# A change to a kernel

A Trainium2 kernel in raw Bass. Each change is traced through the code before it is run; then its result is given, and at the end why.

## The inputs

From the reference program:

~~~python
kernel_name = 'mk_perceiver_d4_seqx_r8_7ef273'
~~~

The reference program's inputs, by name, type and shape:

~~~text
x: float32 [64, 32, 128]
ctx_1024: float32 [64, 257, 128]
L0_xattn_W1: float32 [128, 128]
L0_xattn_b1: float32 [128]
L0_xattn_W2: float32 [128, 128]
L0_xattn_b2: float32 [128]
L0_xattn_gamma: float32 [128]
L0_xattn_beta: float32 [128]
L0_attn_A_log: float32 [128, 16]
L0_attn_D_param: float32 [128]
L0_attn_W_delta: float32 [128, 128]
L0_attn_b_delta: float32 [128]
L0_attn_W_B: float32 [128, 16]
L0_attn_W_C: float32 [128, 16]
L0_attn_W_router: float32 [128, 4]
L0_attn_Wg: float32 [4, 128, 256]
L0_attn_Wu: float32 [4, 128, 256]
L0_attn_Wd: float32 [4, 256, 128]
L0_attn_wn_exp: float32 [4, 256]
L0_attn_norm_w: float32 [128]
L0_ffn_router_w: float32 [128, 4]
L0_ffn_router_b: float32 [4]
L0_ffn_wq: float32 [4, 128, 128]
L0_ffn_bq: float32 [4, 128]
L0_ffn_wk: float32 [4, 128, 128]
L0_ffn_bk: float32 [4, 128]
L0_ffn_wv: float32 [4, 128, 128]
L0_ffn_bv: float32 [4, 128]
L0_ffn_wo: float32 [4, 128, 128]
L0_ffn_bo: float32 [4, 128]
L1_xattn_edge_index: int32 [2, 16]
L1_xattn_Wq: float32 [128, 128]
L1_xattn_bq: float32 [128]
L1_xattn_Wk: float32 [128, 128]
L1_xattn_bk: float32 [128]
L1_xattn_Wv: float32 [128, 128]
L1_xattn_bv: float32 [128]
L1_attn_w_q: float32 [128, 128]
L1_attn_w_k: float32 [128, 128]
L1_attn_w_v: float32 [128, 128]
L1_attn_w_o: float32 [128, 128]
L1_ffn_w12: float32 [8, 256, 128]
L1_ffn_w3: float32 [8, 128, 128]
L1_ffn_shared_w1: float32 [512, 128]
L1_ffn_shared_w2: float32 [512, 128]
L1_ffn_shared_w3: float32 [128, 512]
L1_ffn_router_w: float32 [8, 128]
L1_ffn_expert_bias: float32 [8]
L2_xattn_hW: float32 [128, 128]
L2_xattn_hb: float32 [128]
L2_xattn_cW: float32 [128, 128]
L2_xattn_cb: float32 [128]
L2_xattn_qW: float32 [128, 128]
L2_xattn_qb: float32 [128]
L2_xattn_kW: float32 [128, 128]
L2_xattn_kb: float32 [128]
L2_xattn_vW: float32 [128, 128]
L2_xattn_vb: float32 [128]
L2_xattn_oW: float32 [128, 128]
L2_xattn_ob: float32 [128]
L2_attn_wq: float32 [128, 128]
L2_attn_bq: float32 [128]
L2_attn_wk: float32 [128, 128]
L2_attn_bk: float32 [128]
L2_attn_wv: float32 [128, 128]
L2_attn_bv: float32 [128]
L2_attn_wo: float32 [128, 128]
L2_attn_bo: float32 [128]
L2_ffn_gate_w: float32 [16, 128]
L2_ffn_w1: float32 [16, 128, 512]
L2_ffn_w2: float32 [16, 512, 128]
L3_xattn_ln1_g: float32 [128]
L3_xattn_ln1_b: float32 [128]
L3_xattn_ln2_g: float32 [128]
L3_xattn_ln2_b: float32 [128]
L3_xattn_Wq: float32 [128, 1024]
L3_xattn_Wkv: float32 [128, 2048]
L3_xattn_Wo: float32 [1024, 128]
L3_attn_w_qkvw: float32 [128, 512]
L3_attn_w_out: float32 [128, 128]
L3_ffn_ln1_g: float32 [128]
L3_ffn_ln1_b: float32 [128]
L3_ffn_ln2_g: float32 [128]
L3_ffn_ln2_b: float32 [128]
L3_ffn_Wq: float32 [128, 128]
L3_ffn_Wk: float32 [128, 128]
L3_ffn_Wv: float32 [128, 128]
L3_ffn_Wo: float32 [128, 128]
L3_ffn_Wg: float32 [128, 8]
L3_ffn_W1: float32 [8, 128, 512]
L3_ffn_b1: float32 [8, 512]
L3_ffn_W2: float32 [8, 512, 128]
L3_ffn_b2: float32 [8, 128]
~~~

## The kernel

This version passes the check below. Parts that the changes do not touch are left out, as marked.

~~~python
from contextlib import ExitStack
import numpy as np
import concourse.bass as bass
from concourse import mybir
F32 = mybir.dt.float32
BF16 = mybir.dt.bfloat16
I32 = mybir.dt.int32
ALU = mybir.AluOpType
ACT = mybir.ActivationFunctionType
AXX = mybir.AxisListType.X
P = 128
NB, S, D = 64, 32, 128
NTOK = NB * S
NT = NTOK // P
# ... lines 15 to 17 left out
U = 257
UA = U - 1
# ... lines 20 to 30 left out
class Tally:
    def __init__(self, nc, stack):
        self.nc, self.stack, self.sems, self.at = nc, stack, {}, {}
        self.dry = True
# ... lines 35 to 53 left out
    layer, _, work = name.partition("_")
    work = work if len(layer) <= 2 else name
    return KIND.get(work, work)
class View:
    def __init__(self, tally, engine):
        self.tally, self.engine, self.count, self.seen, self.n = tally, engine, {}, {}, 0
    def done(self, name, key, by=1):
        t, sem = self.tally, f"{self.engine}_{work_of(name)}"
        self.count[sem] = self.count.get(sem, 0) + by
        assert not t.dry or (name, key) not in t.at, (name, key)
        t.at[name, key] = sem, self.count[sem]
        return t.sem(sem), by
    def step(self):
        self.n += 1
        return self.done(f"{self.engine}_step", self.n)
    def prev(self):
        return f"{self.engine}_step", self.n
    def due(self, *events):
        out = {}
        for event in events:
            if event is None:
                continue
            name, key = event
            if any(isinstance(k, int) and k < 0 for k in (key if isinstance(key, tuple) else (key,))):
                continue
            sem, value = ("any", 1) if self.tally.dry else self.tally.at[event]
            if value > max(self.seen.get(sem, 0), out.get(sem, 0)):
                out[sem] = value
        if self.tally.dry:
            return []
        self.seen.update(out)
        return [(self.tally.sem(sem), value) for sem, value in out.items()]
class Region:
    def __init__(self, arena, lo, hi):
        self.arena, self.at, self.hi = arena, lo, hi
    def take(self, *shape, parts=P):
        n = int(np.prod(shape))
        lo = self.at
        self.at += n
        assert self.at <= self.hi, ("region full", self.at, self.hi)
        ap = self.arena[0:parts, lo:lo + n]
        if len(shape) == 2:
            ap = ap.rearrange("p (a b) -> p a b", a=shape[0])
        if len(shape) == 3:
            ap = ap.rearrange("p (a b c) -> p a b c", a=shape[0], b=shape[1])
        return ap
# ... lines 100 to 123 left out
    return sum(w for _, w in pack)
# ... lines 125 to 142 left out
class Ground:
    def __init__(self, nc, stack, t):
        self.nc, self.t = nc, t
        self.arena = arena = stack.enter_context(nc.sbuf_tensor("arena", [P, ARENA], F32))
        self.PS = stack.enter_context(nc.psum_tensor("PS", [P, 8, 512], F32))
        keep = Region(arena, 0, 7200)
        self.X, self.XN = keep.take(NT, D), keep.take(NT, D)
        self.XT = keep.take(NTOK)
        self.small = keep.take(NT, 8)
        self.const_words = keep.take(width(CONST_PACK))
        self.C = columns(CONST_PACK, self.const_words)
        self.LATE_LO = keep.hi
        self.MID_LO = self.LATE_LO + width(LATE_PACK)
        self.MID_HI = self.MID_LO + width(MID_PACK)
        self.W0_LO = ARENA - width(L0_PACK)
        self.X0_WORDS = sum(n for name, n in L0_PACK if name.startswith("x0_"))
        self.w0_words = arena[:, self.W0_LO:ARENA]
        self.mid_words = arena[:, self.MID_LO:self.MID_HI]
        self.late_words = arena[:, self.LATE_LO:self.MID_LO]
        self.W = {**columns(L0_PACK, self.w0_words), **columns(MID_PACK, self.mid_words),
                  **columns(LATE_PACK, self.late_words)}
# ... lines 164 to 172 left out
def norm_stats_dve(e, T, tag, q, src, eps, small, ready=None, twice=False, by_act=False):
# ... lines 174 to 201 left out
def norm_apply_dve(e, T, tag, q, dst, src, small, gamma=None, beta=None, twice=False):
# ... lines 203 to 224 left out
def norm_dve(e, T, tag, dst, src, eps, small, ready=None, gamma=None, beta=None, twice=False):
# ... lines 226 to 237 left out
def norm_pool(e, T, g, tag, small, twice=False, qs=range(NQ)):
# ... lines 239 to 242 left out
    norm_pool(e, T, g, tag, small, qs=(q,))
# ... lines 244 to 247 left out
def norm_apply_act(e, T, tag, q, x, small):
    for w in T.due(("norm_shift", (tag, q))):
        e.wait_ge(*w)
    for t in range(4 * q, 4 * q + 4):
        i = e.activation(x[:, t, :], x[:, t, :], ACT.Identity, scale=small[:, t, 7:8], bias=small[:, t, 1:2])
# ... lines 253 to 261 left out
def warm_pe(e, g, b, n):
    for _ in range(n):
        e.matmul(g.PS[:, b, :], g.C["ident"], g.const_words[:, 0:512], start=True, stop=True)
def idle_pe(e, T, g, free, b, n):
    for w in T.due(free[b]):
        e.wait_ge(*w)
    warm_pe(e, g, b, n)
def cols_pe(e, T, g, tag, src, free, banks, ready=None, warm=(0, 0, 0, 0), qs=range(NQ)):
    for q in qs:
# ... lines 271 to 273 left out
        warm_pe(e, g, b, warm[q])
        for w in T.due(*(ready(q) if ready else [("normed", (tag, q))])):
            e.wait_ge(*w)
        for j in range(4):
            i = e.transpose(g.PS[:, b, P * j:P * j + P], src[:, 4 * q + j, :], g.C["ident"])
# ... lines 279 to 287 left out
def cols_act(e, T, g, tag, dst, banks, by_position=False, qs=range(0, NQ, 2)):
    for q in qs:
# ... lines 290 to 292 left out
        e.copy(o, i).then_inc(*T.done("cols_act", (tag, q)))
def cols_dve(e, T, g, tag, dst, banks, by_position=False, qs=range(1, NQ, 2)):
# ... lines 295 to 299 left out
def lin_pe(e, T, g, tag, w_, src, free, banks, ready, qs=range(NQ)):
# ... lines 301 to 307 left out
def lin_act(e, T, g, tag, dst, banks, bias=None, qs=range(0, NQ, 2)):
    n = dst.shape[0]
    for q in qs:
# ... lines 311 to 313 left out
        if bias is None:
            e.copy(o, i).then_inc(*T.done("lin_act", (tag, q)))
        else:
            e.activation(o, i, ACT.Identity, bias=bias).then_inc(*T.done("lin_act", (tag, q)))
def lin_dve(e, T, g, tag, dst, banks, bias=None, qs=range(1, NQ, 2)):
    n = dst.shape[0]
    for q in qs:
# ... lines 321 to 323 left out
        if bias is None:
            e.tensor_copy(o, i).then_inc(*T.done("lin_dve", (tag, q)))
        else:
            e.tensor_scalar(o, i, bias, None, ALU.add).then_inc(*T.done("lin_dve", (tag, q)))
# ... lines 328 to 336 left out
def shift_pe(e, T, g, tag, src, column, b, free, ready):
# ... lines 338 to 343 left out
    free[b] = ("shift", tag)
def shift_dve(e, T, g, tag, dst, b, scale):
    for w in T.due(("shift_out", tag)):
        e.wait_ge(*w)
    e.tensor_scalar(dst, g.PS[:, b, 0:NT], scale, None, ALU.mult).then_inc(*T.done("shift", tag))
def soft_dve(e, T, tag, x, n, small):
    wide = [P, NT, n]
    e.tensor_reduce(small, x, AXX, ALU.max).then_inc(*T.step())
# ... lines 352 to 356 left out
    e.tensor_reduce(small, x, AXX, ALU.add).then_inc(*T.step())
# ... lines 358 to 365 left out
def soft_act(e, T, tag, x):
    for w in T.due(("soft_less", tag)):
        e.wait_ge(*w)
    e.activation(x, x, ACT.Exp).then_inc(*T.done("soft_exp", tag))
def pick_dve(e, T, g, sel, v, rows, n, k, room):
# ... lines 371 to 375 left out
    for i in range(k):
        for w in T.due(T.prev()):
            e.wait_ge(*w)
        e.tensor_reduce(top, v, AXX, ALU.max).then_inc(*T.step())
# ... lines 380 to 387 left out
        e.tensor_reduce(first, key, AXX, ALU.max).then_inc(*T.step())
# ... lines 389 to 402 left out
def rows_to_x_dve(e, T, g, tag, b, q, bias=None, tmp=None):
# ... lines 404 to 406 left out
    if bias is None:
        e.tensor_tensor(x, ps, x, ALU.add).then_inc(*T.done("rows_read", (tag, q)))
    else:
        e.tensor_tensor(tmp, ps, spread(bias, [P, 4, D], 1), ALU.add).then_inc(*T.done("rows_read", (tag, q)))
# ... lines 411 to 413 left out
class Layer:
    begun, follower = False, None
    unread = 2
# ... lines 417 to 424 left out
        norm_pool(e, T, self.g, self.n, self.g.small, qs=(q,))
    def start_dve(self, e, T, by_position=False):
# ... lines 427 to 432 left out
        cols_dve(e, T, g, self.n, g.XT, range(4), by_position)
    def start_pe(self, e, T, free, fill=None):
        g = self.g
        if self.begun:
            warm_pe(e, g, 0, self.unread)
        fence_before(e, T, self.n)
        warm = (0, 0, 0, 0) if self.begun else WARM
        cols_pe(e, T, g, self.n, g.XN, free, range(4), warm=warm, qs=range(NQ - 1))
        if fill is not None:
            fill()
        cols_pe(e, T, g, self.n, g.XN, free, range(4), warm=warm, qs=(NQ - 1,))
    def start_act(self, e, T, by_position=False):
        fence_before(e, T, self.n)
        cols_act(e, T, self.g, self.n, self.g.XT, range(4), by_position)
    def start_pool(self, e, T):
        fence_before(e, T, self.n)
        for q in (NQ - 1,) if self.begun else range(NQ):
            self.begin_pool(e, T, q)
        for w in T.due(("normed", (self.n, NQ - 1))):
            e.wait_ge(*w)
    def sp(self, e, T):
# ... lines 454 to 465 stand in the diff
        return f"x_context{i % self.NS}", (self.tag, i)
    def keys(self, i, j):
        return self.words[i % self.NS][:, U * j:U * j + U]
    def rows(self, i, j):
        return self.words[i % self.NS][:, self.KEYS + D * j:self.KEYS + D * j + D]
    def last(self, i):
        return self.words[i % self.NS][:, self.KEYS + self.ROWS:]
    def ended(self, i, after):
        q, k = divmod(i - 4 - after, 4)
        return q if k == 0 and 0 <= q < NQ else None
    def sp(self, e, T, tiles):
        for i in tiles:
            for w in T.due(("x_read", (self.tag, i - self.NS))):
                e.wait_ge(*w)
            e.dma_start(self.words[i % self.NS], self.g.t["ctx"][i]).then_inc(*T.done(*self.context(i), 16))
# ... lines 481 to 490 stand in the diff
                k = e.matmul(PS[S * j:S * j + S, b, 0:U], self.qT[:, P * i + S * j:P * i + S * j + S], self.keys(i, j),
                             start=True, stop=True)
# ... lines 493 to 503 stand in the diff
            h, b = i % 2, 6 + i % 2
            for w in T.due(free[b], ("x_pT", (tag, i))):
                e.wait_ge(*w)
            for j in range(BT):
                for k in range(2):
                    m = e.matmul(PS[S * j:S * j + S, b, 0:D], self.pT[h][:, P * k + S * j:P * k + S * j + S],
                                 self.rows(i, 2 * j + k), start=k == 0, stop=k == 1)
# ... lines 511 to 519 stand in the diff
                sums(i - 1)
            if NT <= i:
                idle_pe(e, T, g, free, i % 2, idle(i))
            more(i)
# ... lines 524 to 533 stand in the diff
            if i + 1 < NT:
                exps(i + 1)
# ... lines 536 to 555 stand in the diff
                e.tensor_scalar(st[:, 1:2], st[:, 0:1], -self.scale, None, ALU.mult).then_inc(*T.done("x_negmax", (tag, i)))
                return
            shift = self.shift[:, i:i + 1]
            e.scalar_tensor_tensor(out=st[:, 4:5], in0=st[:, 0:1], scalar=self.scale, in1=shift, op0=ALU.mult,
                                   op1=ALU.add).then_inc(*T.step())
            for w in T.due(T.prev()):
# ... lines 562 to 572 stand in the diff
            if i + 1 < NT:
                maxima(i + 1)
            if 0 <= i - 1 < NT:
                output(i - 1)
            more(i)
class L0Cross(Layer):
    n, STEPS = 0, NT + 9
    STATS_AT, ROOT_AT, ROWS_AT = {19: (0,), 21: (1, 2), 24: (3,)}, {20: (0,), 21: (1, 2)}, {21: (0,), 23: (1, 2)}
    def __init__(self, g):
# ... lines 582 to 588 stand in the diff
        g, t = self.g, self.g.t
        e.dma_start(g.X, t["x"].rearrange("(t p) d -> p t d", p=P)).then_inc(*T.done("in_x", 0, 16))
        e.dma_start(g.const_words, t["const"]).then_inc(*T.done("in_const", 0, 16))
        self.x.sp(e, T, range(4))
        n = g.X0_WORDS
        e.dma_start(g.w0_words[:, 0:n], t["w0"][:, 0:n]).then_inc(*T.done("in_weights", "x0", 16))
        self.x.sp(e, T, range(4, NT))
        e.dma_start(g.w0_words[:, n:], t["w0"][:, n:]).then_inc(*T.done("in_weights", "first", 16))
    def pe(self, e, T):
# ... lines 598 to 601 left out
        def more(i):
            q = self.x.ended(i, 3)
            if q is not None:
                cols_pe(e, T, g, "x0_o", self.O, free, (4,), lambda q: [("x0_z", q)], qs=(q,))
# ... lines 606 to 617 left out
    def act(self, e, T):
# ... lines 619 to 621 left out
        cols_act(e, T, g, 0, g.XT, range(4))
        def more(i):
# ... lines 624 to 627 left out
            if q is not None:
                norm_apply_act(e, T, "x0_o", q, self.O, self.small2)
# ... lines 630 to 633 left out
            if q is not None:
                for w in T.due(("ffn_hidden", (0, q)), ("in_weights", "x0")):
                    e.wait_ge(*w)
                e.activation(self.hT[:, cut(q)], g.PS[:, 5, :], ACT.Relu, bias=g.W["x0_b1"]).then_inc(*T.done("ffn_relu", (0, q)))
        self.x.act(e, T, more, self.STEPS)
    def pool(self, e, T):
# ... lines 640 to 648 left out
        for i in range(self.STEPS):
# ... lines 650 to 658 left out
            if q is not None:
                for w in T.due(("x0_z", q)):
                    e.wait_ge(*w)
                e.tensor_tensor(quarter(self.tmp, q), quarter(self.O, q), spread(g.W["x0_b2"], [P, 4, D], 1),
                                ALU.add).then_inc(*T.done("x0_z_b2", q))
    def dve(self, e, T):
        g, O, tmp = self.g, self.O, self.tmp
# ... lines 666 to 668 left out
        cols_dve(e, T, g, 0, g.XT, range(4))
        def more(i):
# ... lines 671 to 681 left out
            if q is not None:
                o = quarter(O, q)
# ... lines 684 to 686 left out
                norm_stats_dve(e, T, "x0_o", q, O, 1e-6, self.small2, lambda q: [("x0_residual", q)], by_act=True)
            q = self.x.ended(i, 3)
            if q is not None:
                o = quarter(O, q)
# ... lines 691 to 708 left out
class L0Attn(Layer):
    n, SN, E, F, RING = 1, 16, 4, 256, 8
    unread = 5
    YB, BB, CB, GB, UB, DB, MB = 0, 1, 2, 3, 4, 6, 7
    def __init__(self, g):
        self.g = g
        SN, E, RING = self.SN, self.E, self.RING
        room = g.room(1)
# ... lines 717 to 731 left out
        assert S * 10.0 * np.sqrt(D) < 1.0e4
    STATES = NQ * SN
    PREP, EXPERT = 2, 22
    STEPS = 16 * (NQ - 1) + 22 + 4 * 4 + 12
# ... lines 736 to 747 left out
    def last(self, i, after):
        n = self.unit(i, after)
        return n // self.E if n is not None and n % self.E == self.E - 1 else None
    def place(self, n):
        return divmod(n, self.E)
    def pe(self, e, T):
        g, PS, SN, E, F = self.g, self.g.PS, self.SN, self.E, self.F
# ... lines 755 to 758 left out
        def prepare(q, k):
            if k == 0:
                for w in T.due(free[self.MB], cols(1, q)):
                    e.wait_ge(*w)
                e.matmul(PS[0:96, self.MB, :], W["a0_WBC"], g.XT[:, cut(q)], start=True, stop=True).then_inc(*T.done("a0_bc", q))
                free[self.MB] = ("a0_rest", q)
            if k == 2:
                for w in T.due(free[self.DB], cols(1, q)):
                    e.wait_ge(*w)
                e.matmul(PS[:, self.DB, :], W["a0_Wdelta"], g.XT[:, cut(q)], start=True, stop=True).then_inc(*T.done("a0_z", q))
# ... lines 769 to 846 left out
    def act(self, e, T):
        g, PS, SN, E = self.g, self.g.PS, self.SN, self.E
# ... lines 849 to 852 left out
        e.activation(self.negA, g.W["a0_A"], ACT.Exp).then_inc(*T.done("a0_expA", 0))
        def prepare(q, k):
            c, r = cut(q), self.rest[q % 2]
            if k == 0:
                for w in T.due(("a0_bc", q)):
                    e.wait_ge(*w)
                e.copy(parts[0:96, c], PS[0:96, self.MB, :]).then_inc(*T.done("a0_high", q))
            if k == 2:
                for w in T.due(("a0_rest", q)):
                    e.wait_ge(*w)
                e.copy(parts[32:64, c], r[32:64]).then_inc(*T.step())
                e.copy(parts[64:96, c], r[64:96]).then_inc(*T.done("a0_middle", q))
# ... lines 865 to 868 left out
            if k == 4:
                for w in T.due(("a0_soft", ("abs", q))):
                    e.wait_ge(*w)
                e.activation(dab[:, c], dab[:, c], ACT.Exp, scale=-1.0).then_inc(*T.done("a0_soft", ("exp", q)))
                for w in T.due(("a0_low", q)):
                    e.wait_ge(*w)
                e.copy(parts[64:96, c], r[64:96]).then_inc(*T.done("a0_parts", q))
            if k == 5:
                for w in T.due(("a0_soft", ("exp", q))):
                    e.wait_ge(*w)
                e.activation(dab[:, c], dab[:, c], ACT.Ln, bias=1.0).then_inc(*T.done("a0_soft", ("ln", q)))
        def decay(j):
# ... lines 881 to 885 left out
            e.activation(a_view, d_view, ACT.Exp, scale=self.negA[:, s:s + 1]).then_inc(*T.done("a0_decay", j))
# ... lines 887 to 890 left out
        for i in range(self.STEPS):
# ... lines 892 to 898 left out
            if q is not None:
                for w in T.due(("a0_logit", q)):
                    e.wait_ge(*w)
                e.activation(quarter(self.probs, q), quarter(self.probs, q), ACT.Exp).then_inc(*T.done("a0_soft_exp", q))
            q = self.ended(i, 24)
            if q is not None:
                for w in T.due(("a0_yturned", q)):
                    e.wait_ge(*w)
                e.copy(quarter(self.acc, q), four(PS[:, self.DB, :])).then_inc(*T.done("a0_acc", q))
# ... lines 908 to 921 left out
            if n is not None:
# ... lines 923 to 925 left out
                for j in range(4):
                    m = e.activation(self.tmp[n % 2][:, j, :], PS[:, self.DB, D * j:D * j + D], ACT.Copy,
                                     scale=self.gate[:, 4 * q + j:4 * q + j + 1])
# ... lines 929 to 937 left out
    def pool(self, e, T):
# ... lines 939 to 944 left out
        for i in range(self.STEPS):
            j = i - 1
            if 0 <= j < self.STATES:
# ... lines 948 to 950 left out
                e.tensor_tensor(u, u, g.XT[:, self.part(j)], ALU.mult).then_inc(*T.done("a0_u", j))
# ... lines 952 to 973 left out
    def dve(self, e, T):
        g, PS, SN, E, F = self.g, self.g.PS, self.SN, self.E, self.F
# ... lines 976 to 1008 left out
        def route(q, part):
            probs, soft, sel = quarter(self.probs, q), self.soft[:, 4 * q:4 * q + 4], quarter(self.sel, q)
            wide = [P, 4, E]
            if part == 0:
# ... lines 1013 to 1015 left out
                e.tensor_reduce(soft, logits, AXX, ALU.max).then_inc(*T.step())
# ... lines 1017 to 1022 left out
            e.tensor_reduce(soft, probs, AXX, ALU.add).then_inc(*T.step())
# ... lines 1024 to 1043 left out
            e.tensor_reduce(sel, more, AXX, ALU.add).then_inc(*T.step())
# ... lines 1045 to 1049 left out
            e.tensor_reduce(soft, probs, AXX, ALU.add).then_inc(*T.step())
# ... lines 1051 to 1136 left out
class HeadAttention:
    def __init__(self, g, tag, room, qT, kT, ready, xT, wv, scale, OT, *, key_mask=None, block=None, softcap=None,
                 bias_col=None, bias_row=None, repeated=None, keepall=False):
        self.g, self.tag, self.qT, self.kT, self.ready, self.xT = g, tag, qT, kT, ready, xT
        self.wv, self.scale, self.OT, self.key_mask, self.block = wv, scale, OT, key_mask, block
        self.softcap, self.bias_col, self.bias_row, self.repeated = softcap, bias_col, bias_row, repeated
        self.keepall = keepall
        self.kB = [room.take(BT * HG * S) for _ in range(3)]
        if repeated is None:
            self.xR = [room.take(BT * HG * S) for _ in range(3)]
        self.pr = [room.take(H, S) for _ in range(NT if keepall else 3)]
        self.pT = [room.take(NG * P) for _ in range(2)]
        self.vB = [room.take(BT * D) for _ in range(3)]
        self.mx, self.sm = room.take(NT, H), room.take(NT, H)
        self.rest = room
# ... lines 1152 to 1158 left out
        g, PS, at0 = self.g, self.g.PS, self.score_bank(i)
# ... lines 1160 to 1174 left out
        PS, b, x = self.g.PS, 4 + i % 2, self.tile(i)
# ... lines 1176 to 1182 left out
        PS, p = self.g.PS, self.pr[i % len(self.pr)].rearrange("p (g h) k -> p g (h k)", g=NG)
# ... lines 1184 to 1190 left out
        PS = self.g.PS
# ... lines 1192 to 1199 left out
    def pe(self, e, T, free, fill=None):
# ... lines 1201 to 1210 left out
    def dve_less(self, e, T, i):
# ... lines 1212 to 1214 left out
        if self.softcap is None:
# ... lines 1216 to 1218 left out
            e.tensor_reduce(m4, sc, AXX, ALU.max).then_inc(*T.step())
# ... lines 1220 to 1223 left out
        else:
# ... lines 1225 to 1230 left out
            e.tensor_reduce(self.mx[:, i, :], p, AXX, ALU.max).then_inc(*T.step())
# ... lines 1232 to 1250 left out
    def dve(self, e, T, fill=None):
        tag = self.tag
        for i in range(NT + 2):
            if 0 <= i - 1 < NT:
# ... lines 1255 to 1257 left out
                e.tensor_reduce(sm, self.pr[(i - 1) % 3], AXX, ALU.add).then_inc(*T.step())
# ... lines 1259 to 1266 left out
    def act_repeat(self, e, T, i):
# ... lines 1268 to 1272 left out
        e.copy(d4, spread(x3, [P, BT, HG, S], 2)).then_inc(
            *T.done("h_repeated", (self.tag if self.repeated is None else "shared", i)))
    def act_exp(self, e, T, i):
        tag, p = self.tag, self.pr[i % len(self.pr)]
        if self.softcap is not None:
            sc = self.g.PS[:, 0:NG, 0:P].rearrange("p g (h k) -> p g h k", h=HG)
            for n in range(NG):
                for w in T.due(("h_scores", (tag, i)), ("h_turned", (tag, i - 3))):
                    e.wait_ge(*w)
                k = e.activation(p.rearrange("p (g h) k -> p g h k", g=NG)[:, n], sc[:, n], ACT.Tanh,
                                 scale=self.scale / self.softcap)
# ... lines 1284 to 1286 left out
        if self.softcap is None:
            e.activation(p, p, ACT.Exp, scale=self.scale).then_inc(*T.done("h_exp", (tag, i)))
        else:
            e.activation(p, p, ACT.Exp).then_inc(*T.done("h_exp", (tag, i)))
    def act_turned(self, e, T, i):
        for w in T.due(("h_turned", (self.tag, i)), ("h_average", (self.tag, i - 2))):
            e.wait_ge(*w)
        e.copy(self.pT[i % 2], self.g.PS[:, 6, :]).then_inc(*T.done("h_pT", (self.tag, i)))
    def act_out(self, e, T, i):
# ... lines 1296 to 1298 left out
        if self.bias_col is None:
            e.copy(o, ps).then_inc(*T.done("h_out", (self.tag, i)))
        else:
            e.activation(o, ps, ACT.Identity, bias=self.bias_col).then_inc(*T.done("h_out", (self.tag, i)))
    def act(self, e, T, fill=None):
# ... lines 1304 to 1340 left out
class HeadStream:
    BANK = 5
    def __init__(self, g, tag, room, parts, xT, scale, OT, block=None, softcap=None):
        self.g, self.tag, self.parts, self.xT, self.scale, self.OT, self.block = g, tag, parts, xT, scale, OT, block
        self.softcap = softcap
        self.N = len(parts) * NT
        self.kB = [room.take(BT * HG * S) for _ in range(3)]
        self.pr = [room.take(H, S) for _ in range(3)]
        self.pT = [room.take(NG * P) for _ in range(2)]
        self.vB = [room.take(BT * D) for _ in range(3)]
        self.mx = [room.take(H) for _ in range(3)]
        self.rest = [room.take(P) for _ in range(2)]
# ... lines 1353 to 1356 left out
    def done(self, m):
        x, i = divmod(m - 6, NT)
        return (x, i // 4) if i % 4 == 0 and 0 <= x < len(self.parts) else None
    def pe(self, e, T, free, more):
        g, tag, PS = self.g, self.tag, self.g.PS
        def scores(m):
            (qT, kT, ready, keys, wv, mask), i = self.part(m)
            for w in T.due(*free_of(free, 0), ("h_keys", (tag, m)), *ready(i // 4)):
                e.wait_ge(*w)
            for n in range(NG):
                r = slice(S * n, S * n + S)
                for b in range(BT):
                    at = P * i + S * b
                    k = e.matmul(PS[S * b:S * b + S, n, 0:P], qT[r, at:at + S], self.kB[m % 3][r, P * b:P * b + P],
                                 start=True, stop=mask is None)
            for n in range(NG if mask is not None else 0):
                k = e.matmul(PS[:, n, 0:P], self.block, spread(mask(i), [P, HG, S], 1), start=False, stop=True)
            k.then_inc(*T.done("h_scores", (tag, m)))
            for n in range(NG):
                free[n] = ("h_less" if self.softcap is None else "h_tanh"), (tag, m)
# ... lines 1377 to 1418 left out
    def dve(self, e, T, more):
        g, tag, PS = self.g, self.tag, self.g.PS
        def less(m):
# ... lines 1422 to 1425 left out
            e.tensor_reduce(m4, sc, AXX, ALU.max).then_inc(*T.step())
# ... lines 1427 to 1452 left out
    def act(self, e, T, more):
        tag, PS = self.tag, self.g.PS
# ... lines 1455 to 1462 left out
        for m in range(self.N + 3):
            if m < self.N:
                p, scale, before = self.pr[m % 3], self.scale, "h_less"
                if self.softcap is not None:
                    for w in T.due(("h_scores", (tag, m)), ("h_turned", (tag, m - 3))):
                        e.wait_ge(*w)
                    e.activation(p.rearrange("p (g h) k -> p g (h k)", g=NG), PS[:, 0:NG, 0:P], ACT.Tanh,
                                 scale=self.scale / self.softcap).then_inc(*T.done("h_tanh", (tag, m)))
                    scale, before = self.softcap, "h_tanh"
# ... lines 1472 to 1474 left out
                e.activation(p, p, ACT.Exp, scale=scale).then_inc(*T.done("h_exp", (tag, m)))
            if 0 <= m - 1 < self.N and self.softcap is None:
                for w in T.due(("h_turned", (tag, m - 1)), ("h_average", (tag, m - 3))):
                    e.wait_ge(*w)
                e.copy(self.pT[(m - 1) % 2], PS[:, 6, :]).then_inc(*T.done("h_pT", (tag, m - 1)))
            more(m)
    def pool(self, e, T, more, first=None, then=None):
# ... lines 1482 to 1505 left out
class L0Ffn(Layer):
    n, E, unread = 2, 4, 8
    def __init__(self, g):
        self.g = g
        E, W = self.E, g.W
        room = g.room(2)
        self.qT, self.OT = [g.XN.rearrange("p t d -> p (t d)"), room.take(NTOK)], room.take(NTOK)
        self.kT = [room.take(NTOK) for _ in range(2)]
        self.probs, self.soft = room.take(NT, E), room.take(NT)
        self.sel, self.work = room.take(NT, E), room.take(NT, E)
        self.tmp = [room.take(4, D) for _ in range(2)]
        self.diag = [room.take(NT, S // 2).bitcast(BF16) for _ in range(E)]
        self.block = room.take(P // 2).bitcast(BF16)
        late = Region(g.arena, g.LATE_LO, g.MID_LO)
        self.wide, self.bias = room.take(E, D), room.take(E, D)
        self.heads = HeadStream(g, "f0", late, [
            (self.qT[x % 2], self.kT[x % 2], lambda q, x=x: [self.made(0, x, q), ("f0_mask", x)],
             lambda q, x=x: [self.made(1, x, q)], W["f0_wv"][:, self.of(x)], lambda i, x=x: self.diag[x][:, i, :]) for x in range(E)], g.XT, 0.5, self.OT, self.block)
        self.room = Region(g.arena, room.at, room.hi)
# ... lines 1525 to 1654 left out
def bias_pool(e, T, g, n, name, bias):
    for q in range(NQ):
# ... lines 1657 to 1659 left out
        e.tensor_tensor(x, x, spread(bias, [P, 4, D], 1), ALU.add).then_inc(*T.done(name, q))
class L1Cross(Layer):
    n, STEPS = 3, NT + 4
    def __init__(self, g):
        self.g = g
        room = g.room(3)
        self.qT, self.kqT, self.qb = room.take(NTOK), room.take(NTOK), room.take(NT)
        self.O = g.XN
        self.scale = float(D) ** -0.5
        self.x = CrossAttention(g, 3, room, self.kqT, self.scale, self.O, 8, shift=self.qb)
# ... lines 1670 to 1724 left out
class L2Cross(Layer):
    n, STEPS, unread = 6, NT + 6, 3
    def __init__(self, g):
        self.g = g
        room = g.room(6)
        self.hT, self.qT, self.cqT = room.take(NTOK), room.take(NTOK), room.take(NTOK)
        self.qb, self.kc = room.take(NT), room.take(1)
        self.O = g.XN
        self.scale = float(1.0 / np.sqrt(np.float32(D)))
        self.x = CrossAttention(g, 6, room, self.cqT, self.scale, self.O, 7, shift=self.qb)
# ... lines 1735 to 1795 left out
    def dve(self, e, T):
# ... lines 1797 to 1808 left out
        def more(i):
# ... lines 1810 to 1818 left out
            if q is not None:
# ... lines 1820 to 1825 left out
                e.tensor_tensor(self.cqT[:, c], self.cqT[:, c], self.qT[:, c], ALU.add).then_inc(*T.done("x2_sum", q))
# ... lines 1827 to 1836 left out
class GatedExperts:
    def __init__(self, g, tag, room, experts, n_hidden, down, gate):
        self.g, self.tag, self.n_hidden, self.down, self.gate = g, tag, n_hidden, down, gate
        self.places = [(x, q) for x in experts for q in range(NQ)]
        self.hT = [room.take(n_hidden, QW) for _ in range(2)]
        self.tmp = [room.take(4, D) for _ in range(2)]
# ... lines 1843 to 1845 left out
        PS, b, hT, x = self.g.PS, self.bank(n), self.hT[n % 2], self.places[n][0]
# ... lines 1847 to 1869 left out
class L1Attn(Layer):
    n = 4
    KINDS = ("k", "q")
    def __init__(self, g):
        self.g = g
        room = g.room(4)
        self.dst = [room.take(NTOK), room.take(NTOK)]
        self.rows, self.ms = [room.take(NT, D) for _ in range(2)], [room.take(NT, H) for _ in range(2)]
        self.squares = [room.take(4 * H, HD) for _ in range(2)]
        self.OT = room.take(NTOK)
        self.heads = HeadStream(g, 4, room, [(self.dst[1], self.dst[0], lambda q: [cols("a1_q", q)], lambda q: [cols("a1_k", q)],
                                              g.W["a1_wvT"], None)], g.XT, float(1.0 / np.sqrt(np.float32(HD))), self.OT,
                                softcap=50.0)
# ... lines 1883 to 1910 left out
    def act(self, e, T):
        g = self.g
        self.start_act(e, T)
        for n in range(2 * NQ + 1):
            if n < 2 * NQ:
# ... lines 1916 to 1921 left out
                e.copy(quarter(self.rows[n % 2], q), four(ps)).then_inc(*T.done("a1_rows", n))
            if n:
# ... lines 1924 to 1926 left out
                e.activation(mq, mq, ACT.Sqrt, scale=1.0 / HD, bias=g.C["eps_root"]).then_inc(*T.done("a1_sqrt", n - 1))
# ... lines 1928 to 1945 left out
    def dve(self, e, T):
        g = self.g
        self.start_dve(e, T)
        for n in range(2 * NQ + 1):
            if n < 2 * NQ:
# ... lines 1951 to 1953 left out
                e.tensor_reduce(mq, self.squares[n % 2], AXX, ALU.add).then_inc(*T.done("a1_sum", n))
# ... lines 1955 to 1971 left out
class L1Ffn(Layer):
    n, E, HS = 5, 8, 512
    def __init__(self, g):
        self.g = g
        E, HS, W = self.E, self.HS, g.W
        room = g.room(5)
        self.sc, self.sel, self.work = room.take(NT, E), room.take(NT, E), room.take(NT, E)
        self.room = Region(g.arena, room.at, room.hi)
        room.take(600)
        self.sg = [room.take(QW) for _ in range(3)]
        self.routed = GatedExperts(g, "f1_routed", room, range(E), 1, lambda x, f: W["f1_w3T"][:, D * x:D * x + D],
                                   lambda x, q: self.sc[:, 4 * q:4 * q + 4, x])
        self.shared = GatedExperts(g, "f1_shared", room, [E], HS // P, lambda x, f: W["f1_s3T"][:, D * f:D * f + D],
                                   lambda x, q: None)
        self.order, at = [], 0
        for part in (self.routed, self.shared):
            for n in range(len(part.places)):
                self.order.append((part, n, at))
                at += part.n_hidden
# ... lines 1991 to 1995 left out
    def pe(self, e, T):
# ... lines 1997 to 2003 left out
        before = None
        for part, n, at in self.order:
            x, q = part.places[n]
            for f in range(part.n_hidden):
                k = at + f
                b = 2 * (k % 3)
                for b, w_, name, after in zip((b, b + 1), self.weights(x, f), ("f1_gate", "f1_up"), ("f1_silu", "f1_hidden")):
                    for w in T.due(free[b], cols(5, q)):
                        e.wait_ge(*w)
                    e.matmul(g.PS[:, b, :], w_, g.XT[:, cut(q)], start=True, stop=True).then_inc(*T.done(name, k))
# ... lines 2014 to 2030 left out
        e.activation(self.sc, self.sc, ACT.Exp, scale=-1.0).then_inc(*T.done("f1_exp", 0))
# ... lines 2032 to 2037 left out
    def pool(self, e, T):
        self.start_pool(e, T)
        for part, n, at in self.order:
            if part is self.shared and n < NQ:
                last = self.routed.places.index((self.E - 1, part.places[n][1]))
# ... lines 2043 to 2069 left out
        before = None
# ... lines 2071 to 2089 left out
class L2Attn(Layer):
    n = 7
    KEEP = min(S, max(1, int(np.log(S))))
    def __init__(self, g):
        self.g = g
        W = g.W
        room = g.room(7)
        self.qT, self.kT, self.OT = room.take(NTOK), room.take(NTOK), room.take(NTOK)
        self.heads = HeadAttention(g, 7, room, self.qT, self.kT, lambda q: [lin("a2_q", q), lin("a2_k", q)], g.XT, W["a2_wvT"],
                                   float(np.float32(1.0) / np.sqrt(np.float32(HD))), self.OT, bias_row=W["a2_bv"], keepall=True)
        self.best, self.sel = room.take(2 * BT, S), room.take(2 * BT, S)
        self.pick_room = Region(g.arena, room.at, room.hi)
        room.take(1200)
        self.tmp = [room.take(4, D) for _ in range(2)]
# ... lines 2104 to 2112 left out
        for b, src, ready, name, after in ((0, h.mx.rearrange("p t h -> p (t h)"), ("h_less", (7, NT - 1)), "a2_best_turned", "a2_best"),
                                           (1, self.sel.rearrange("p a s -> p (a s)"), ("a2_sel", 0), "a2_sel_turned", "a2_chosen")):
# ... lines 2115 to 2179 left out
class L2Ffn(Layer):
# ... lines 2181 to 2185 left out
    def __init__(self, g):
        self.g = g
        E = self.E
        room = g.room(8)
# ... lines 2190 to 2196 left out
        self.room = Region(g.arena, room.at, room.hi)
# ... lines 2198 to 2200 left out
        self.before = [room.take(NT, E), room.take(NT, E)]
# ... lines 2202 to 2275 left out
        self.after.free = free
# ... lines 2277 to 2339 left out
        before, other = self.before
# ... lines 2341 to 2395 left out
class L3Cross(Layer):
# ... lines 2397 to 2399 left out
    def __init__(self, g):
        self.g = g
        NH, NS, UL, UP = self.NH, self.NS, self.UL, self.UP
        room = Region(g.arena, g.MID_LO, g.MID_HI)
        self.qk, self.vo = room.take(NH, D), room.take(NH, D)
        self.kr = [room.take(BT * 2, D) for _ in range(3)]
        self.last, self.lsq, self.lst = room.take(D, parts=NB), room.take(D, parts=NB), room.take(2, parts=NB)
        self.small, self.st = room.take(NT, 8), room.take(2, 12)
        room = Region(g.arena, ARENA - self.EARLY, ARENA)
        self.kr.append(room.take(BT * 2, D))
        self.kt = [room.take(BT, UL) for _ in range(3)]
        self.lastT, self.kst = room.take(NB), [room.take(BT * 2, 8) for _ in range(2)]
        room = Region(g.arena, g.MID_HI + self.SKIP, ARENA - self.EARLY)
        self.v3 = room.take(NB // 2, D)
        self.qt = [g.W[f"x3_{side}"].rearrange("p (b n) -> p b n", b=BT) for side in ("left", "right")]
        self.pr = room.take(2 * 4 * 2 * UP).rearrange("p (m k u) -> p m k u", m=2, k=4)
        self.pT = [room.take(2, NH * S) for _ in range(3)]
        self.p3 = [room.take(NH * S) for _ in range(2)]
        self.oT = [room.take(NH, P) for _ in range(2)]
# ... lines 2419 to 2469 left out
        W, PS = self.g.W, self.g.PS
# ... lines 2471 to 2523 left out
    def extra(self, e, T, i):
# ... lines 2525 to 2529 left out
        lat, last = g.XT[:, P * i:P * i + P].rearrange("p (b s) -> p b s", s=S), self.lastT[:, BT * i:BT * i + BT].unsqueeze(2)
# ... lines 2531 to 2565 left out
    def pe(self, e, T):
        g, W, PS, NH, NS, UL, free = self.g, self.g.W, self.g.PS, self.NH, self.NS, self.UL, self.free
# ... lines 2568 to 2588 left out
        def scores(n):
            i, j = divmod(n, BT)
            for k in range(4):
                for w in T.due(free[k], ("k3_kT", (i, 1)), ("k3_extra", i), self.query(i, 2), self.query(i, 3)):
                    e.wait_ge(*w)
                m = e.matmul(PS[:, k, 0:UL], self.qt[i % 2][:, j, P * k:P * k + P], self.kt[i % 3][:, j, :], start=True, stop=True)
                if k % 2:
                    m.then_inc(*T.done("k3_scores", (n, k // 2)))
                free[k] = ("k3_exp", (n, k))
# ... lines 2598 to 2669 left out
        g, PS, NS, UL = self.g, self.g.PS, self.NS, self.UL
# ... lines 2671 to 2750 left out
    def dve(self, e, T):
        g, W, PS, NS, UL, UP = self.g, self.g.W, self.g.PS, self.NS, self.UL, self.UP
# ... lines 2753 to 2790 left out
        def normal(n):
            st = self.st[:, n % 2]
# ... lines 2793 to 2845 left out
class L3Attn(Layer):
    n, NP, J, CN = 10, 16, 16, 4
    def __init__(self, g):
        self.g = g
        NP, CN = self.NP, self.CN
        self.JU, self.NU = JU, NU = self.J // 2, 2 * CN
        room = g.room(10)
        self.z = room.take(NP, 4 * D)
        self.z6 = self.z.rearrange("p h (c r j e) -> p c r e j h", c=CN, r=4, e=2)
        self.pa, self.pb, self.ex = ([room.take(JU, NP * NP) for _ in range(2)] for _ in range(3))
        self.vp = [room.take(2, JU * NP * NP) for _ in range(2)]
        self.least, self.total = room.take(2, JU * NP), room.take(2, JU * NP)
        self.o = g.XN.rearrange("p t d -> p (t d)").rearrange("p (c h f) -> p c h f", c=CN, h=NP)
        self.back = [self.z[:, 0:4, P * c:P * c + P] for c in range(CN)]
        self.wide = [P, JU, NP, NP]
# ... lines 2861 to 2864 left out
    def scores(self, u):
        return self.g.PS[:, 4 * (u % 2):4 * (u % 2) + 4, :].rearrange("p b (j n) -> p (b j) n", n=self.NP * self.NP)
# ... lines 2867 to 2884 left out
        g, W, PS, NP, free = self.g, self.g.W, self.g.PS, self.NP, dict.fromkeys(range(8))
# ... lines 2886 to 2931 left out
    def act(self, e, T):
        g, PS = self.g, self.g.PS
        self.start_act(e, T, by_position=True)
# ... lines 2935 to 2940 left out
        for u in range(self.NU):
# ... lines 2942 to 2945 left out
            e.activation(PS[:, 4 * (u % 2):4 * (u % 2) + 4, :], PS[:, 4 * (u % 2):4 * (u % 2) + 4, :], ACT.Exp,
                         scale=float(2 ** -0.5)).then_inc(*T.done("m3_exp_again", u))
# ... lines 2948 to 2970 left out
        g, W, PS, NP, JU = self.g, self.g.W, self.g.PS, self.NP, self.JU
        self.start_dve(e, T, by_position=True)
# ... lines 2973 to 3033 left out
class L3Ffn(Layer):
# ... lines 3035 to 3039 left out
    def __init__(self, g):
        self.g = g
        E, W = self.E, g.W
        room = g.room(11)
        self.small = room.take(NT, 8)
        self.hr = room.take(NT, D)
        self.qT, self.kT, self.OT = room.take(NTOK), room.take(NTOK), room.take(NTOK)
# ... lines 3047 to 3119 left out
        g, W, E, C, free = self.g, self.g.W, self.E, self.g.C, dict.fromkeys(range(8))
# ... lines 3121 to 3618 left out
~~~

## The check

Each version is built for the chip and then run in the instruction-level simulator with its race detector on. The run must end, and the outputs must be finite and agree with the reference within bounds. A version can fail by a data race, a semaphore race, a deadlock, NaN or inf, wrong values, a read of memory that it has not written, or a refusal by the build. The simulator fills memory that was never written with NaN and refuses most reads of bytes that still belong to an earlier tile.

## Change 1, to the kernel above

~~~diff
--- before.py
+++ after.py
@@ -454,12 +454,13 @@
         pass
 class CrossAttention:
     KEYS, ROWS, LAST = BT * U, BT * 2 * D, D
-    def __init__(self, g, tag, room, qT, scale, O, slots, shift=None):
+    def __init__(self, g, tag, room, qT, scale, O, slots, shift=None, unread=0):
         self.g, self.tag, self.qT, self.scale, self.O, self.shift, self.NS = g, tag, qT, scale, O, shift, slots
+        self.unread = unread
         self.words = [room.take(self.KEYS + self.ROWS + self.LAST) for _ in range(slots)]
-        self.pr = [room.take(U) for _ in range(2)]
+        self.pr = [room.take(U) for _ in range(3)]
         self.pT = [room.take(2 * P) for _ in range(2)]
-        self.st = [room.take(5) for _ in range(3)]
+        self.st = [room.take(5) for _ in range(4)]
     def output(self, q):
         return "x_out", (self.tag, 4 * q + 3)
     def context(self, i):
@@ -481,10 +482,10 @@
     def pe(self, e, T, free, ready, more, steps, idle):
         g, tag, PS = self.g, self.tag, self.g.PS
         def scores(i):
-            b = i % 2
+            b = i % 3
             for w in T.due(free[b], *ready(i // 4)):
                 e.wait_ge(*w)
-            warm_pe(e, g, b, 1)
+            warm_pe(e, g, b, self.unread)
             for w in T.due(self.context(i)):
                 e.wait_ge(*w)
             for j in range(BT):
@@ -493,11 +494,11 @@
             k.then_inc(*T.done("x_scores", (tag, i)))
             free[b] = ("x_exp", (tag, i))
         def turn(i):
-            h, b = i % 2, 2 + i % 2
+            b = 3
             for w in T.due(free[b], ("x_exp", (tag, i))):
                 e.wait_ge(*w)
             for j in range(2):
-                k = e.transpose(PS[:, b, P * j:P * j + P], self.pr[h][:, P * j:P * j + P], g.C["ident"])
+                k = e.transpose(PS[:, b, P * j:P * j + P], self.pr[i % 3][:, P * j:P * j + P], g.C["ident"])
             k.then_inc(*T.done("x_turned", (tag, i)))
             free[b] = ("x_pT", (tag, i))
         def sums(i):
@@ -511,9 +512,10 @@
             m.then_inc(*T.done("x_sum", (tag, i)))
             free[b] = ("x_read", (tag, i))
         scores(0)
+        scores(1)
         for i in range(steps):
-            if i + 1 < NT:
-                scores(i + 1)
+            if i + 2 < NT:
+                scores(i + 2)
             if i < NT:
                 turn(i)
             if 0 <= i - 1 < NT:
@@ -524,10 +526,10 @@
     def act(self, e, T, more, steps):
         g, tag, PS = self.g, self.tag, self.g.PS
         def exps(i):
-            st = self.st[i % 3]
-            for w in T.due(("x_negmax", (tag, i)), ("x_turned", (tag, i - 2)), ("x_read", (tag, i - 2))):
-                e.wait_ge(*w)
-            e.activation(self.pr[i % 2], PS[:, i % 2, 0:U], ACT.Exp, bias=st[:, 1:2], scale=self.scale,
+            st = self.st[i % 4]
+            for w in T.due(("x_negmax", (tag, i)), ("x_turned", (tag, i - 3)), ("x_read", (tag, i - 3))):
+                e.wait_ge(*w)
+            e.activation(self.pr[i % 3], PS[:, i % 3, 0:U], ACT.Exp, bias=st[:, 1:2], scale=self.scale,
                          accum_out=st[:, 2:3]).then_inc(*T.done("x_exp", (tag, i)))
         exps(0)
         for i in range(steps):
@@ -536,20 +538,20 @@
             if i < NT:
                 for w in T.due(("x_turned", (tag, i)), ("x_sum", (tag, i - 2))):
                     e.wait_ge(*w)
-                e.copy(self.pT[i % 2], PS[:, 2 + i % 2, 0:2 * P]).then_inc(*T.done("x_pT", (tag, i)))
+                e.copy(self.pT[i % 2], PS[:, 3, 0:2 * P]).then_inc(*T.done("x_pT", (tag, i)))
             if 0 <= i - 1 < NT:
                 o = self.O[:, i - 1, :]
                 for w in T.due(("x_read", (tag, i - 1))):
                     e.wait_ge(*w)
-                e.activation(o, o, ACT.Identity, scale=self.st[(i - 1) % 3][:, 3:4]).then_inc(*T.done("x_out", (tag, i - 1)))
+                e.activation(o, o, ACT.Identity, scale=self.st[(i - 1) % 4][:, 3:4]).then_inc(*T.done("x_out", (tag, i - 1)))
             more(i)
     def dve(self, e, T, more, steps):
         tag, PS = self.tag, self.g.PS
         def maxima(i):
-            st = self.st[i % 3]
-            for w in T.due(("x_scores", (tag, i)), ("x_out", (tag, i - 3))):
-                e.wait_ge(*w)
-            e.tensor_reduce(st[:, 0:1], PS[:, i % 2, 0:U], AXX, ALU.max).then_inc(*T.step())
+            st = self.st[i % 4]
+            for w in T.due(("x_scores", (tag, i)), ("x_out", (tag, i - 4))):
+                e.wait_ge(*w)
+            e.tensor_reduce(st[:, 0:1], PS[:, i % 3, 0:U], AXX, ALU.max).then_inc(*T.step())
             for w in T.due(T.prev()):
                 e.wait_ge(*w)
             if self.shift is None:
@@ -562,11 +564,13 @@
                 e.wait_ge(*w)
             e.tensor_tensor(st[:, 1:2], shift, st[:, 4:5], ALU.subtract).then_inc(*T.done("x_negmax", (tag, i)))
         def output(i):
-            st, o = self.st[i % 3], self.O[:, i, :]
+            st, o = self.st[i % 4], self.O[:, i, :]
+            for w in T.due(("x_exp", (tag, i))):
+                e.wait_ge(*w)
             e.reciprocal(st[:, 3:4], st[:, 2:3]).then_inc(*T.step())
-            for w in T.due(("x_sum", (tag, i)), self.context(i), ("x_exp", (tag, i))):
-                e.wait_ge(*w)
-            e.scalar_tensor_tensor(out=o, in0=self.last(i), scalar=self.pr[i % 2][:, UA:U], in1=PS[:, 6 + i % 2, 0:D],
+            for w in T.due(("x_sum", (tag, i)), self.context(i)):
+                e.wait_ge(*w)
+            e.scalar_tensor_tensor(out=o, in0=self.last(i), scalar=self.pr[i % 3][:, UA:U], in1=PS[:, 6 + i % 2, 0:D],
                                    op0=ALU.mult, op1=ALU.add).then_inc(*T.done("x_read", (tag, i)))
         maxima(0)
         for i in range(steps):
@@ -582,7 +586,7 @@
         self.g = g
         room = g.room(0)
         self.O = room.take(NT, D)
-        self.x = CrossAttention(g, 0, room, g.XT, 1.0 / float(np.sqrt(np.float32(D) + np.float32(1e-8))), self.O, 8)
+        self.x = CrossAttention(g, 0, room, g.XT, 1.0 / float(np.sqrt(np.float32(D) + np.float32(1e-8))), self.O, 8, unread=1)
         self.tmp, self.small2 = room.take(NT, D), room.take(NT, 8)
         self.oT, self.hT = room.take(NTOK), room.take(NTOK)
     def sp(self, e, T):
~~~

### Trace

1. Hunks in order.
 - `CrossAttention.__init__`: new argument `unread=0`; `self.pr` 2 to 3 tiles of 257 words; `self.st` 3 to 4 tiles of 5 words.
 - `pe.scores`: bank `i % 2` becomes `i % 3`; the warm count becomes `self.unread`.
 - `pe.turn`: bank `2 + i % 2` becomes 3; source `self.pr[i % 3]`.
 - `pe` loop: `scores(1)` is added ahead, and `scores(i + 2)` runs in trip i.
 - `act`: `exps` uses `st[i % 4]`, `pr[i % 3]`, bank `i % 3`, and waits on tile i-3; the pT copy reads bank 3; the x_out scale comes from `st[(i - 1) % 4]`.
 - `dve`: `maxima` uses `st[i % 4]`, bank `i % 3` and x_out of i-4; `output` waits x_exp before the reciprocal, and the second wait loses it.
 - `L0Cross`: passes `unread=1`.

2. Score banks. The line is `for w in T.due(free[b], *ready(i // 4))`, then `free[b] = ("x_exp", (tag, i))`. Tiles 0, 1, 2 take banks 0, 1, 2; tile 3 takes bank 0 after x_exp(0); tile 8 takes bank 2 after x_exp(5); tile 15 takes bank 0 after x_exp(12). Is the DVE reader of that bank also finished? `exps(i)` waits x_negmax(i), which DVE raises after the max and after a wait on its step, so x_exp covers both readers. DVE and ACT do not read one bank together, since exp follows negmax. This matters because the Trainium skill's PSUM page says that any two engines on one bank and quadrant collide, reads included. The writer, DVE and ACT all use `i % 3`, so the indices agree.

3. The turn bank. `turn(i)` waits `free[3]`, which is x_pT(i-1), and x_exp(i). ACT copies from bank 3 after x_turned(i), then raises x_pT(i). One bank, strictly alternating. Bank 2 no longer receives turned data, and the copy no longer reads it.

4. What stood in banks 0 to 3 before the loop? In L0, ACT's `cols_act` reads q = 0 and 2, DVE's `cols_dve` q = 1 and 3. How `cols_pe` records `free` is left out. It receives the same `free` in the printed `more` call, and the previous version also put first writes into all four banks under `free[b]`. The new first writes to 0, 1, 2, 3 look up the same four entries. In L0, scores also need XT, whose preparation consists of these reads.

5. `pr` with three slots. `exps(i)` writes `pr[i % 3]`; the prior occupant is tile i-3. Its readers are the transposes of `turn(i-3)` and column UA in DVE's `output(i-3)`. The waits name `("x_turned", (tag, i - 3))` and `("x_read", (tag, i - 3))`. Tile 3 waits tile 0; tile 15 waits tile 12; tiles 0 to 2 skip by the negative-key line. Both readers are covered.

6. `st` with four slots. Columns 0, 1 and 4 are written by `maxima(i)` after x_out(i-4). ACT's x_out(i-4) stands behind exp(i-4) in a queue that the skill calls strict FIFO, and x_read(i-4), which x_out waited on, itself followed a direct x_exp wait. Column 2 is written by `exps(i)`; its old reader, the reciprocal of i-4, precedes x_read(i-4) and hence x_read(i-3) on DVE. Column 3 is written by the reciprocal of i; its old reader x_out(i-4) was awaited in `maxima(i)`. All users write `% 4`, including `(i - 1) % 4` at the x_out scale.

7. Does the reciprocal still see the finished accumulator? In the old order, trip i ran `maxima(i + 1)` first, and scores(i+1) had waited x_exp(i-1), so the order came indirectly. Now scores(i+1) sits in bank `(i+1) % 3` and implies only x_exp(i-2). That would leave `st[:, 2:3]` unordered. The added `for w in T.due(("x_exp", (tag, i)))` before `e.reciprocal` supplies the order directly. The moved wait also still precedes the scalar operand `self.pr[i % 3][:, UA:U]`. The reciprocal result is consumed on ACT after x_read(i), raised by the next DVE instruction; the pair keeps its order.

8. Can the lookahead lock up? Trip 0 of PE: scores(0), scores(1), scores(2), turn(0). scores(2) needs no exp. ACT: exps(0), then in trip 0 exps(1), copy 0. DVE: maxima(0), maxima(1).
 Middle, trip 7: PE scores(9) needs x_exp(6) and context 9; turn(7) needs x_exp(7) and x_pT(6); sums(6) follows x_pT(6). ACT exps(8) needs negmax(8), turned(5), read(5); copy 7 needs turned(7) and sum(5); x_out(6) needs read(6). DVE maxima(8) needs scores(8), from PE trip 6, and x_out(4); output(6) needs x_exp(6) and x_sum(6). Every need points to an earlier trip, or to PE work in this trip that itself asks only earlier trips.
 Last, trip 13 issues scores(15); trips 14 and 15 issue none. No cycle appears.

9. Context slots. scores(i+2) waits context i+2, whose DMA waits x_read(i+2-NS): with 8 slots x_read(i-6), with 7 slots x_read(i-5). Both precede trip i. A slot is refilled only after x_read, which follows x_sum, which follows scores on the in-order TensorE. The per-slot semaphore names `x_context{i % self.NS}` are unchanged.

10. Idle matmuls still use `i % 2`. Trip 16 takes bank 0, whose last reader is x_exp(15) because 15 % 3 = 0, and `free[0]` says so. Trip 17 takes bank 1, with x_exp(13). The wait for x_exp(15) in `turn(15)` also puts the unguarded `warm_pe(e, g, 0, self.unread)` of a begun next layer behind x_exp(15). So that old hazard stays ordered.

11. Warm count 0 in layers 3 and 6. Does any reader need the warm output? Readers take `0:U`, and the four score matmuls with `start=True` write 32 rows each over columns 0 to 256, which is all 128 partitions. Columns 257 to 511 are not read by the cross attention. `CrossAttention.unread` is set for every instance by the default.

12. Earlier use of `ready(1)`: scores(4) now runs in trip 2 instead of 3, before `more(2)`. In L0 the whole XT is made before. The producers of `kqT` and `cqT` in layers 3 and 6 are left out; x2_sum adds into `cqT` inside `more`, at an unprinted trip. Earlier score reads make any later overwrite of `cqT` safer, but nothing printed settles the producer side.

13. Space: 257 + 5 = 262 words, 1048 bytes more per partition in each cross layer. The room bounds and ARENA are left out, so the total cannot be formed; `assert self.at <= self.hi` would refuse an overflow. The seven slots of layer 6 hint at a tight room, and a slot is 1028 + 1024 + 128 = 2180 words, well above the growth.

14. Weighing: rings, banks and waits move together, and no printed line leaves an access unordered. The riskiest new access is the reciprocal's read of `st[:, 2:3]`, closed by the added x_exp wait. What remains is an unseen region limit, then an unseen producer inside `more`. The forecast is that the version passes.

Verdict before the run: it passes the check (chance of passing: 84 in 100).

### Result

The version passed the check. It also gave the right result on a Trainium2 chip.

## Why change 1 passed

A near version failed with a data race:

~~~text
RaceCondition: Single-core race (core 0)
READ(arena) without proper synchronization with prior op WRITE(arena) which is Activation instruction #3, but this READ is only synchronized with Activation instructions through #2.
Prior Instruction I-21019 : ACT Activation wait:S[s_dve_negmax]>=1 out=[dt.float32@arena_set+26688:[[53200, 128], [1, 257]], dt.float32@arena_set+27973:[[53200, 128], [1, 1]]] in=[dt.float32@PS_set:[[4096, 128], [1, 257]], dt.float32@arena_set+27972:[[53200, 128], [1, 1]], 0.0883883491610206, 0] func=ActivationFunctionType.Exp  update:S[s_act_exp]++1
[cut]
~~~

From that version to this one:

~~~diff
--- before.py
+++ after.py
@@ -566,6 +566,8 @@
         def output(i):
             st, o = self.st[i % 4], self.O[:, i, :]
+            for w in T.due(("x_exp", (tag, i))):
+                e.wait_ge(*w)
             e.reciprocal(st[:, 3:4], st[:, 2:3]).then_inc(*T.step())
-            for w in T.due(("x_sum", (tag, i)), self.context(i), ("x_exp", (tag, i))):
+            for w in T.due(("x_sum", (tag, i)), self.context(i)):
                 e.wait_ge(*w)
             e.scalar_tensor_tensor(out=o, in0=self.last(i), scalar=self.pr[i % 3][:, UA:U], in1=PS[:, 6 + i % 2, 0:D],
~~~

The riskiest place is `e.reciprocal(st[:, 3:4], st[:, 2:3])`, which reads on DVE the `accum_out` that ACT writes. With two score banks the order came indirectly. Before `output(i)`, for i up to 13, DVE had run `maxima(i + 2)`, which waits for scores(i+2), and those had waited `x_exp` of tile i to reuse its bank. With three banks scores(i+2) waits only for tile i-1, and tile 2 finds bank 2 free of any earlier exp. Only tile 0 of each cross layer loses its order: from tile 1 on, DVE has waited for x_sum(i-1) in `output(i - 1)`, and PE issues sums(i-1) after `turn(i)`, which waits `x_exp` of tile i. The new wait on `("x_exp", (tag, i))` before the reciprocal gives the order directly.

The near version kept that wait after the reciprocal. Its message names ACT instruction I-21019, waiting `S[s_dve_negmax]>=1`, so tile 0. It writes 257 words at 26688 (`pr[0]`) and one word at 27973. From 26688, three `pr` tiles (771 words) and two `pT` tiles (512) put `st[0]` at 27971, so 27973 is `st[:, 2:3]`. The reader is cut from the message; it is the reciprocal, because the moved wait is all that differs and the reciprocal is the only instruction that it newly covers.

The rule comes from the message and the code: a read on one engine needs a wait that covers its writer on another engine. The near version on a chip: not run.

The trace in hindsight. Step 7 decided it: it found the lost indirect order and the line that replaces it. Its "That would leave `st[:, 2:3]` unordered" is true for tile 0 only, since for later tiles the x_sum wait of the tile before still covers the exp. Step 8 is false in "Every need points to an earlier trip, or to PE work in this trip": in trip 7 `exps(8)` needs `x_negmax` of 8 and x_out(6) needs x_read(6), both DVE work of trip 7. There is still no cycle, since `maxima(8)` asks only earlier trips and `output(6)` adds x_sum(6) from PE. Step 11 is false in "set for every instance by the default": `L0Cross` passes `unread=1`. Steps 4, 12 and 13 rested on left-out lines; the pass settles for the checker the space, the producers of `kqT` and `cqT`, and the first bank writes.

To carry over. When a ring of score banks grows from two to three, check which reads on another engine were ordered only through the reuse of a bank, and see that each has its own wait on the writer before the first read.
